# A change to a kernel

A Trainium2 kernel in raw Bass. Each change is traced through the code before it is run; then its result is given, and at the end why.

## The inputs

From the reference program:

~~~python
kernel_name = 'mk_gnn_resnorm_d1_gnn_r32_c59dbb'
_drawn_inputs = setup_inputs
def setup_inputs(seed: int=0):
    np.random.seed(seed)
    _w = jnp.asarray
    def _rec_inputs():
        import jax
        import jax.numpy as jnp
        _gk = jax.random.key(seed)
        x = -0.0003713 + 1 * jax.random.normal(jax.random.fold_in(_gk, 1), (3125, 256), jnp.float32)
        src = jax.random.randint(jax.random.fold_in(_gk, 2), (50000,), 0, 3125, jnp.int32)
        dst = jax.random.randint(jax.random.fold_in(_gk, 3), (50000,), 0, 3125, jnp.int32)
        _o = jnp.argsort(dst, stable=True)
        src = src[_o]
        dst = dst[_o]
        edge_type_8 = jax.random.randint(jax.random.fold_in(_gk, 12), (50000,), 0, 8, jnp.int32)
        return (x, src, dst, edge_type_8)
    x, src, dst, edge_type_8 = _rec_inputs()
    def _L0_gnn_setup():
        import jax, jax.numpy as jnp
        import numpy as np
        N, E = (50000, 25000)
        IN = HID = OUT = 256
        K = 3
        def _gcn_norm(edge_index, num_nodes):
            row, col = (edge_index[0], edge_index[1])
            deg = jax.ops.segment_sum(jnp.ones((edge_index.shape[1],), jnp.float32), col, num_segments=num_nodes)
            dis = jnp.where(deg > 0, jax.lax.rsqrt(jnp.maximum(deg, 1.0)), 0.0)
            return dis[row] * dis[col]
        def _tagconv(x, src, dst, norm, W, b):
            out = x @ W[0]
            h = x
            for k in range(1, K + 1):
                msg = norm[:, None] * h[src]
                h = jax.ops.segment_sum(msg, dst, num_segments=x.shape[0])
                out = out + h @ W[k]
            return out + b
        key = jax.random.key(seed)
        ks = jax.random.split(key, 9)
        s = 0.02
        return {'x': jax.random.normal(ks[0], (N, IN), dtype=jnp.float32), 'edge_index': jax.random.randint(ks[1], (2, E), 0, N, dtype=jnp.int32), 'edge_type': jax.random.randint(ks[2], (E,), 0, 8, dtype=jnp.int32), 'W1': jax.random.normal(ks[3], (K + 1, IN, HID), dtype=jnp.float32) * s, 'b1': jnp.zeros((HID,), dtype=jnp.float32), 'W2': jax.random.normal(ks[4], (K + 1, HID, HID), dtype=jnp.float32) * s, 'b2': jnp.zeros((HID,), dtype=jnp.float32), 'W3': jax.random.normal(ks[5], (K + 1, HID, OUT), dtype=jnp.float32) * s, 'b3': jnp.zeros((OUT,), dtype=jnp.float32)}
    _L0_gnn_all = _L0_gnn_setup()
    _L0_gnn_in = {k: v for k, v in _L0_gnn_all.items() if k in ('W1', 'b1', 'W2', 'b2', 'W3', 'b3')}
    del _L0_gnn_all
    return {'x': x, 'src': src, 'dst': dst, 'edge_type_8': edge_type_8, 'L0_gnn_W1': _L0_gnn_in['W1'], 'L0_gnn_b1': _L0_gnn_in['b1'], 'L0_gnn_W2': _L0_gnn_in['W2'], 'L0_gnn_b2': _L0_gnn_in['b2'], 'L0_gnn_W3': _L0_gnn_in['W3'], 'L0_gnn_b3': _L0_gnn_in['b3']}
def setup_inputs(seed=0):
    import zlib
    import numpy as np
    out = dict(_drawn_inputs(seed))
    spreads = {'L0_gnn_b1': (0.0, 0.544), 'L0_gnn_b2': (0.0, 0.1), 'L0_gnn_b3': (0.0, 0.1)}
    factors = {'L0_gnn_W1': 3.608}
    for name, (base, spread) in spreads.items():
        noise = np.random.default_rng([zlib.crc32(name.encode()), seed]).standard_normal(out[name].shape)
        drawn = base * np.exp(spread * noise) if base else spread * noise
        out[name] = jnp.asarray(drawn.astype(out[name].dtype))
    for name, factor in factors.items():
        out[name] = (out[name] * factor).astype(out[name].dtype)
    return out
~~~

## The kernel

This version passes the check below. Parts that the changes do not touch are left out, as marked.

~~~python
from contextlib import ExitStack
import concourse.bass as bass
from concourse import mybir
P = 128
N = 3125
E = 50000
F = 256
NT = 25
NP = NT * P
TAIL = N - (NT - 1) * P
GW = 11
NG = 285
BG = 95
NQ = 3
KEYS = NT * GW
WIN = 256
GRAN = 16
NR = 12
BV = 8
NO = 3
FAR = 10000.0
RB = 4
SC = 2048.0
SV = 16.0
EPS = 1e-5
XL = 2 * NT + 16
NCH = -(-E // P)
PT = 9
LOW = 2.0 ** -10
HIGH = 60000.0
AMAX = 87.5
NAM = 4 * NT
ALU = mybir.AluOpType
ACT = mybir.ActivationFunctionType
AX = mybir.AxisListType
F32 = mybir.dt.float32
F16 = mybir.dt.float16
F8 = mybir.dt.float8e4
I32 = mybir.dt.int32
I16 = mybir.dt.int16
U8 = mybir.dt.uint8
def rows(t):
    return P if t < NT - 1 else TAIL
def schedule():
    out = [("T", 0, 0), ("T", 0, 1)]
    for t in range(NT):
        if t + 2 < NT:
            out.append(("T", 0, t + 2))
        out.append(("P", 0, 3, t))
    for L in range(3):
# ... lines 51 to 63 left out
def general_path(nc, x, edges, Ws, bb, vd, out, A8, bank, cst, dg, w, g, lnb, identf, onesf, S, s_msg):
# ... lines 65 to 67 left out
    def take(n, dt=F32):
        v = region[:, at[0]:at[0] + 4 * n].bitcast(dt)
        at[0] += 4 * n
        return v
# ... lines 72 to 84 left out
    def op(name, fn, inc=1):
        line.append((name, fn, inc))
    def loop(fns, lp):
        line.append(("loop", fns, lp))
    def opened(e):
        e.sem_inc(S["s_ld"], 1)
        e.sem_inc(S["s_turn"], 1)
# ... lines 92 to 102 left out
    DG = bank[7]
    op("pe", lambda e: e.matmul(DG[:, 0:NT], oh[:, 0:P], oh[:, 0:NT], start=True, stop=False, skip_group_check=True))
    loops = [0]
    def deg_dve(e, i, n0):
        e.wait_ge(S["s_ld"], i + n0 + 1)
        e.tensor_scalar(oh[:, 0:P], iot[:, 0:P], dlo[:, bass.ds(i, 1)], None, ALU.is_equal)
        e.tensor_scalar(oh[:, P:P + NT], iot[:, 0:NT], dhi[:, bass.ds(i, 1)], None,
                        ALU.is_equal).then_inc(S["s_lp"], 1)
    def deg_pe(e, i, n0):
        e.wait_ge(S["s_lp"], i + n0 + 1)
        e.matmul(DG[:, 0:NT], oh[:, 0:P], oh[:, P:P + NT], start=False, stop=False,
                 skip_group_check=True).then_inc(S["s_ld"], 1)
    loop({"dve": deg_dve, "pe": deg_pe}, 0)
    op("dve", lambda e: e.tensor_copy(dg[:, 0, :], DG[:, 0:NT]))
# ... lines 117 to 128 left out
    def turned(t):
        for c in range(2):
            op("pe", lambda e, c=c: e.transpose(bank[6][:, c * P:(c + 1) * P], gt[:, c * P:(c + 1) * P],
                                                identf[:, :]))
        op("dve", lambda e: e.tensor_copy(gTs[:, :, t * P:(t + 1) * P],
                                          bank[6][:, 0:F].rearrange("p (c m) -> p c m", c=2)))
    def project(L, k, t, acc, first):
        for c in range(2):
            op("pe", lambda e, c=c: e.matmul(acc, gTs[:, c, t * P:(t + 1) * P], Wf[:, c, k, :],
                                             start=(first and c == 0), stop=False, skip_group_check=True))
    def v_out(t, acc, b):
        op("dve", lambda e: e.tensor_scalar(wt, acc, cst[:, 0, t:t + 1], None, ALU.mult))
        op("sp", lambda e: e.dma_start(vd[b][t * P:(t + 1) * P, :], wt), 16)
# ... lines 142 to 146 left out
    for L in range(3):
# ... lines 148 to 154 left out
        for k in (2, 1, 0):
            for q in range(NQ):
# ... lines 157 to 162 left out
                def hop_dve(e, i, n0, q=q):
                    e.wait_ge(S["s_ld"], i + n0 + 1)
                    e.tensor_copy(smi[:, 0:1], srcI[:, bass.ds(i, 1)])
                    e.tensor_scalar(sm[:, 0:1], dstF[:, bass.ds(i, 1)], float(-q * PT * P), None,
                                    ALU.add).then_inc(S["s_lp"], 1)
                    e.wait_ge(S["s_lp"], 2 * i + n0 + n0 - NCH + 1)
                    e.tensor_scalar(oh, iot, sm[:, 0:1], None, ALU.is_equal).then_inc(S["s_lp"], 1)
                def hop_pool(e, i, n0, ms=s_msg[loops[0] - 1], src=vd[(k + 1) % 2 if k < 2 else 1]):
                    e.wait_ge(S["s_lp"], 2 * i + n0 + n0 - NCH + 1)
                    e.sem_inc(S["s_pl"], 1)
                    e.indirect_dma_start(msg, None, src[:, :],
                                         bass.IndirectOffsetOnAxis(ap=smi[:, 0:1], axis=0)).then_inc(ms, 16)
                def hop_pe(e, i, n0, ms=s_msg[loops[0] - 1], tiles=tiles, accs=accs):
                    e.wait_ge(S["s_lp"], 2 * i + n0 + n0 - NCH + 2)
                    e.wait_ge(ms, i * 16 + 16)
                    for n, t in enumerate(tiles):
                        mm = e.matmul(accs[t], oh[:, n * P:(n + 1) * P], msg, start=False, stop=False,
                                      skip_group_check=True)
                    mm.then_inc(S["s_ld"], 1)
                loop({"dve": hop_dve, "pool": hop_pool, "pe": hop_pe}, loops[0])
                for t in tiles:
# ... lines 184 to 210 left out
    def run(eng, name):
        turn = 0
        for n, (who, fn, inc) in enumerate(line):
# ... lines 214 to 218 left out
            if who == "loop":
                if name in fn:
                    eng.wait_ge(S["s_turn"], turn)
                    with eng.Fori(0, NCH) as i:
                        fn[name](eng, i, inc * NCH)
                    if name == "pe":
                        eng.wait_ge(S["s_ld"], (inc + 1) * NCH + 1)
                        eng.sem_inc(S["s_turn"], 1)
                turn += 1
                continue
            if who == name:
                eng.wait_ge(S["s_turn"], turn)
                fn(eng).then_inc(S["s_turn"], inc)
            turn += inc
        eng.wait_ge(S["s_turn"], turn)
    return run
def groups_of(t):
    last = [-1] + [min(NG - 1, (P * (i + 1) - 1) // GW) for i in range(NT)]
    return list(range(last[t] + 1, last[t + 1] + 1)) if t < NT else []
def trailing(sched, empty, split):
    out = []
    held = None
# ... lines 241 to 244 left out
        L, k, t = it[1:]
# ... lines 246 to 264 left out
def bass_tag_gnn_layernorm(nc, x, table, heads, edges, Ws, bs, vd, degd, out):
    SCHED = schedule()
    pe_no, v_no, t_no = {}, {}, {}
    for it in SCHED:
        if it[0] == "T":
            t_no[it[1:]] = len(t_no)
        else:
            pe_no[it[1:]] = len(pe_no)
            if it[2] > 0:
                v_no[it[1:]] = len(v_no)
    p_of = {e: key for key, e in pe_no.items()}
    vbuf = {(L, k): (L + 3 - k) % 2 for L in range(3) for k in (3, 2, 1)}
    with ExitStack() as ctx:
        def sb(name, shape, dt):
            return ctx.enter_context(nc.sbuf_tensor(name, shape, dt))
        def ps(name, shape, dt):
            return ctx.enter_context(nc.psum_tensor(name, shape, dt))
        def sem(name):
            return ctx.enter_context(nc.semaphore(name))
        A8 = sb("A8", [P, NT, NP], F8)
        V = [sb(f"V{i}", [P, NT, 512], F16) for i in range(2)]
        gT = sb("gT", [P, NT, 2, 2, P], F16)
        Whl = sb("Whl", [P, 3, 2, 4, 512], F16)
        bb = sb("bb", [P, 3, F], F32)
        identf = sb("identf", [P, P], F32)
        KBk = sb("KBk", [P, 2 * NG], F32)
        KBb = sb("KBb", [P, 2 * NG + BV], F16)
        thS = sb("thS", [P, NQ + GW + 1], F32)
        cS = sb("cS", [P, NQ + GW + 1], F32)
        dgw = sb("dgw", [BG, NQ, GW], F32)
        dgT = sb("dgT", [NT, P], F32)
        iotaK = sb("iotaK", [P, KEYS + 1], F16)
        thr = sb("thr", [P, 2, NQ], F32)
        cnt = sb("cnt", [P, 4], F32)
        idx = sb("idx", [P, 4], I32)
        dg = sb("dg", [P, 8, NT], F32)
        cst = sb("cst", [P, 5, NT], F32)
        xr = sb("xr", [P, RB, F], F32)
        t1 = sb("t1", [P, RB, F], F32)
        t2 = sb("t2", [P, 2, F], F32)
        w = sb("w", [P, RB, F], F32)
        g = sb("g", [P, RB, F], F32)
        lnb = sb("lnb", [P, RB, 12], F32)
        wtmp = sb("wtmp", [P, F], F32)
        stat = sb("stat", [P, 12 * NT + 3], F32)
        ast = sb("ast", [P, NAM], F32)
        chk = sb("chk", [P, 40], F32)
        want = sb("want", [1, 4], F32)
        flag = sb("flag", [1, 2], I32)
        onesf = sb("onesf", [P, 2], F32)
        v1 = V[1][:, :, :].rearrange("p a b -> p (a b)")
        Wraw = v1[:, 0:4096].bitcast(F32).rearrange("p (m n) -> p m n", m=8)
        Wsc = v1[:, 4096:8192].bitcast(F32).rearrange("p (m n) -> p m n", m=8)
        w12 = Whl[:, 1:3, :, :, :].rearrange("p l c k n -> p (l c k n)")
        OB = w12[:, 0:NO * P * BV].rearrange("p (r j v) -> p r j v", r=NO, v=BV)
        OK = w12[:, 3072:3072 + NR * 276].rearrange("p (r e) -> p r e", r=NR)
        iotaB = w12[:, 7168:7168 + P * BV].rearrange("p (j v) -> p j v", v=BV)
        g1 = gT[:, :, :, :, :].rearrange("p a b c d -> p (a b c d)")
        H = g1[:, 0:6250].bitcast(I32)
        junk = g1[:, 6256:6256 + N]
        G = g1[:, 9472:9472 + 3072].bitcast(I32).rearrange("p (q s e) -> p q s e", q=NQ, s=2)
        tmi = w[:, 0:2, :]
        tmf = t1
        bank = [ps(f"pb{i}", [P, 512], F32) for i in range(8)]
        bank_of, free, user = {}, [0, 1, 2, 5, 6], {}
        for e, (L, k, t) in p_of.items():
            few = (L, k) == (0, 2) or (L, k) == (0, 3) and t >= NT - 4
            b = next(i for i in free if not few or i < 5)
            free.remove(b)
            free.append(b)
            bank_of[e] = b
            before = [f for f in range(e) if bank_of[f] == b]
            if before:
                user[e] = before[-1]
        last_init = max(e for e in range(NT) if bank_of[e] > 4)
        PB = [bank[bank_of[e]] for e in range(len(p_of))]
        TB = bank[3:5]
        BB = bank[5:7]
        names = ("s_h s_w s_b s_cst s_cnt s_idx s_gat s_wk s_ki s_kt s_kb s_oh s_vis s_ev s_ob s_dw s_dr s_dz s_dt s_wq s_wi s_deg s_dg s_sq s_cs "
                 "s_whi s_wp s_x s_ps s_a1 s_d1 s_a2 s_v s_gx s_g s_tp s_th s_tl s_z s_ln s_sd s_o s_dd s_st s_ck s_pk s_flag s_turn s_lp s_ld s_pl s_sg s_dl").split()
        S = {n: sem(n) for n in names}
        H16 = H.bitcast(I16).rearrange("p (n two) -> p n two", two=2)[:, :, 0]
        s_xl = [sem(f"s_xl{i}") for i in range(RB)]
        s_ol = [sem(f"s_ol{i}") for i in range(RB)]
        s_msg = [sem(f"s_msg{i}") for i in range(9 * NQ)]
        s_gl = [sem(f"s_gl{i}") for i in range(NQ)]
        block = ctx.enter_context(nc.Block())
        general = general_path(nc, x, edges, Ws, bb, vd, out, A8, bank, cst, dg, w, g, lnb, identf, onesf, S, s_msg)
        def ending(eng, name):
            eng.wait_ge(S["s_flag"], 1)
            bad = eng.value_load(flag[0:1, 0:1], min_val=0, max_val=1)
            with eng.If(bad != 0):
                general(eng, name)
        @block.sync
        def _(sp):
            def store(t):
                sp.wait_ge(S["s_o"], t + 1)
                sp.dma_start(out[t * P:t * P + rows(t), :], g[0:rows(t), t % RB, :]).then_inc(s_ol[t % RB], 16)
            sp.dma_start(H[0:BG, :], heads.rearrange("(a n) -> a n", a=1).broadcast_to([BG, N])).then_inc(S["s_h"], 16)
            for c in range(2):
                sp.dma_start(Wraw[:, 4 * c:4 * c + 4, :], Ws[0][:, c * P:(c + 1) * P, :].rearrange("k f n -> f k n"))\
                  .then_inc(S["s_w"], 16)
            for i in range(RB):
                sp.dma_start(xr[:, i, :], x[i * P:(i + 1) * P, :]).then_inc(s_xl[i], 16)
            for L in range(3):
                sp.dma_start(bb[:, L, :], bs[L].rearrange("(a n) -> a n", a=1).broadcast_to([P, F])).then_inc(S["s_b"], 16)
            sp.wait_ge(S["s_dw"], NQ)
            sp.dma_start(degd[0:NG * GW].rearrange("(q p w) -> p q w", q=NQ, w=GW), dgw[:, :, :])\
              .then_inc(S["s_dr"], 16)
            sp.wait_ge(S["s_dr"], 16)
            sp.wait_ge(S["s_dz"], 1)
            sp.dma_start(dgT[0:NT - 1, :], degd[0:(NT - 1) * P].rearrange("(a b) -> a b", b=P)).then_inc(S["s_dt"], 16)
            sp.dma_start(dgT[NT - 1:NT, 0:TAIL], degd[(NT - 1) * P:N].rearrange("(a b) -> a b", a=1))\
              .then_inc(S["s_dt"], 16)
            for i in range(RB, XL):
                if i < NT + RB:
                    sp.wait_ge(S["s_gx"], i - RB + 1)
                elif i < NT + 16 + RB:
                    sp.wait_ge(S["s_wq"], 3 * (i - RB - NT) + 3)
                else:
                    sp.wait_ge(S["s_z"], i - RB - NT - 16 + 1)
                if NT <= i < NT + 16:
                    L, c, k = 1 + (i - NT) // 8, (i - NT) // 4 % 2, (i - NT) % 4
                    sp.dma_start(xr[:, i % RB, :], Ws[L][k, c * P:(c + 1) * P, :]).then_inc(s_xl[i % RB], 16)
                    continue
                t = i if i < NT else i - NT - 16
                sp.dma_start(xr[0:rows(t), i % RB, :], x[t * P:t * P + rows(t), :]).then_inc(s_xl[i % RB], 16)
                if i - NT - 16 - RB >= 0:
                    store(i - NT - 16 - RB)
            for t in range(NT - RB, NT):
                store(t)
            for i in range(RB):
                sp.wait_ge(s_ol[i], 16 * len(range(i, NT, RB)))
            ending(sp, "sp")
        @block.gpsimd
        def _(pool):
            pool.memset(identf[:, :], 0.0).then_inc(S["s_cst"], 1)
            pool.iota(thr[:, 0, :], pattern=[[GW * BG, NQ]], base=0, channel_multiplier=GW,
                      allow_small_or_imprecise_dtypes=True).then_inc(S["s_cst"], 1)
            pool.iota(thr[:, 1, :], pattern=[[GW * BG, NQ]], base=5, channel_multiplier=GW,
                      allow_small_or_imprecise_dtypes=True).then_inc(S["s_cst"], 1)
            pool.iota(thS[:, 0:NQ], pattern=[[2 * GW * BG, NQ]], base=-1, channel_multiplier=2 * GW,
                      allow_small_or_imprecise_dtypes=True).then_inc(S["s_cst"], 1)
            pool.iota(thS[:, NQ:NQ + GW + 1], pattern=[[-2, GW + 1]], base=GW, channel_multiplier=0,
                      allow_small_or_imprecise_dtypes=True).then_inc(S["s_cst"], 1)
            pool.iota(iotaB, pattern=[[1, P], [0, BV]], base=0, channel_multiplier=0,
                      allow_small_or_imprecise_dtypes=True).then_inc(S["s_cst"], 1)
            pool.iota(iotaK[:, :], pattern=[[1, KEYS + 1]], base=-5, channel_multiplier=0,
                      allow_small_or_imprecise_dtypes=True).then_inc(S["s_cst"], 1)
            pool.memset(KBb[:, 2 * NG:2 * NG + BV], -1.0).then_inc(S["s_cst"], 1)
            pool.memset(dgT[:, :], 0.0).then_inc(S["s_dz"], 1)
            pool.memset(want[:, 0:1], float(E)).then_inc(S["s_cst"], 1)
            pool.memset(want[:, 1:2], 0.0).then_inc(S["s_cst"], 1)
            pool.memset(want[:, 2:3], 15.0).then_inc(S["s_cst"], 1)
            pool.memset(onesf[:, :], 1.0).then_inc(S["s_cst"], 1)
            pool.memset(A8[:, :, (NG - 1) * GW:NP], 0.0).then_inc(S["s_cst"], 1)
            pool.wait_ge(S["s_cst"], 1)
            pool.affine_select(out=identf[:, :], in_=identf[:, :], compare_op=ALU.not_equal, fill=1.0, base=0,
                               pattern=[[-1, P]], channel_multiplier=1).then_inc(S["s_cst"], 1)
            for q in range(NQ):
                pool.wait_ge(S["s_idx"], q + 1)
                pool.indirect_dma_start(G[0:BG, q, :, :].rearrange("p s e -> p (s e)"), None, table[:, :],
                                        bass.IndirectOffsetOnAxis(ap=idx[0:BG, q:q + 1], axis=0)).then_inc(s_gl[q], 16)
            pool.wait_ge(S["s_w"], 32)
            hl = Whl[:, 0].rearrange("p c k n -> p (c k) n")
            pool.tensor_scalar(Wsc, Wraw, SV * SC, None, ALU.mult).then_inc(S["s_wp"], 1)
            pool.wait_ge(S["s_whi"], 1)
            pool.wait_ge(S["s_wp"], 1)
            pool.tensor_scalar(Wraw, hl[:, :, 0:F], SC, None, ALU.mult).then_inc(S["s_wp"], 1)
            pool.wait_ge(S["s_wp"], 2)
            pool.tensor_tensor(hl[:, :, F:512], Wsc, Wraw, ALU.subtract).then_inc(S["s_wp"], 1)
            pool.wait_ge(S["s_cs"], 1)
            for t in range(NT):
                pool.wait_ge(s_xl[t % RB], 16 * (t // RB + 1))
                if t >= RB:
                    pool.wait_ge(S["s_tp"], t - RB + 1)
                pool.tensor_scalar(g[:, t % RB, :], xr[:, t % RB, :], cst[:, 2, t:t + 1], 0.0, ALU.mult,
                                   ALU.add).then_inc(S["s_gx"], 1)
            for i in range(16):
                L, c, k = 1 + i // 8, i // 4 % 2, i % 4
                raw = xr[:, (NT + i) % RB, :]
                pool.wait_ge(S["s_wi"], i + 1)
                pool.tensor_scalar(raw, raw, SV * SC, None, ALU.mult).then_inc(S["s_wq"], 1)
                pool.tensor_scalar(wtmp[:, :], Whl[:, L, c, k, 0:F], SC, None, ALU.mult).then_inc(S["s_wq"], 1)
                pool.wait_ge(S["s_wq"], 3 * i + 2)
                pool.tensor_tensor(Whl[:, L, c, k, F:512], raw, wtmp[:, :], ALU.subtract).then_inc(S["s_wq"], 1)
                pool.wait_ge(S["s_wq"], 3 * i + 3)
            ending(pool, "pool")
        @block.scalar
        def _(act):
            act.wait_ge(S["s_h"], 16)
            act.wait_ge(S["s_cst"], 5)
            for q in range(1, NQ):
                act.activation(V[0][0:BG, 7 * (q - 1):7 * q, :].rearrange("p a b -> p (a b)")[:, 0:N], H16[0:BG, :],
                               ACT.Sign, scale=-2.0, bias=thS[0:BG, q:q + 1],
                               accum_out=cS[0:BG, q:q + 1]).then_inc(S["s_sg"], 1)
            act.wait_ge(S["s_dl"], 1)
            for i in range(GW + 1):
                act.activation(V[0][0:BG, 14, 0:256] if i == 0 else V[0][0:BG, 14 + i // 2, 256 * (i % 2):][:, 0:256],
                               g[0:BG, 0, :], ACT.Sign, scale=2.0, bias=thS[0:BG, NQ + i:NQ + i + 1],
                               accum_out=cS[0:BG, NQ + i:NQ + i + 1]).then_inc(S["s_sg"], 1)
            act.wait_ge(S["s_w"], 32)
            act.activation(Whl[:, 0].rearrange("p c k n -> p (c k) n")[:, :, 0:F], Wraw, ACT.Copy,
                           scale=SV).then_inc(S["s_whi"], 1)
            act.wait_ge(S["s_cst"], 14)
            def columns(gi):
                n = min(GW, N - gi * GW)
                act.wait_ge(S["s_vis"], gi + 1)
                act.activation(A8[:, :, gi * GW:gi * GW + n],
                               BB[gi % 2][:, 0:KEYS].rearrange("p (a w) -> p a w", w=GW)[:, :, 0:n],
                               ACT.Copy, saturate=False).then_inc(S["s_ev"], 1)
            for gi in groups_of(0):
                columns(gi)
            act.wait_ge(S["s_dg"], 2)
            act.activation(dg[:, 2, :], dg[:, 1, :], ACT.Sqrt).then_inc(S["s_sq"], 1)
            act.wait_ge(S["s_cs"], 1)
            for it in trailing(SCHED, 1, 4):
                if it[0] == "B":
                    columns(it[1])
                    continue
                if it[0] == "T":
                    _, L, t = it
                    j = t_no[(L, t)]
                    act.wait_ge(S["s_tp"], j + 1)
                    act.activation(gT[:, t, :, 0, :], TB[j % 2][:, 0:F].rearrange("p (c m) -> p c m", c=2),
                                   ACT.Copy, scale=1.0 / SC).then_inc(S["s_th"], 1)
                    continue
                what, L, k, t = it
                e = pe_no[(L, k, t)]
                if what == "V":
                    v = v_no[(L, k, t)]
                    act.wait_ge(S["s_d1"], e + 1)
                    act.activation(V[vbuf[(L, k)]][:, t, 0:F], PB[e][:, 0:F], ACT.Copy,
                                   scale=1.0 / SC).then_inc(S["s_a2"], 1)
                    if (L, k) == (0, 1) and t < 16:
                        i = NT + t
                        act.wait_ge(s_xl[i % RB], 16 * (i // RB + 1))
                        act.wait_ge(S["s_vis"], NG)
                        act.activation(Whl[:, 1 + t // 8, t // 4 % 2, t % 4, 0:F], xr[:, i % RB, :], ACT.Copy,
                                       scale=SV).then_inc(S["s_wi"], 1)
                    continue
                act.wait_ge(S["s_ps"], e + 1)
                if e >= RB:
                    act.wait_ge(S["s_d1"], e - RB + 1)
                lo = PB[e][:, F:512]
                if k > 0:
                    sc = cst[:, 0, t:t + 1]
                elif L < 2:
                    sc = 1.0 / SV
                else:
                    sc = cst[:, 4, t:t + 1]
                act.activation(t1[:, e % RB, :], lo, ACT.Copy, scale=sc).then_inc(S["s_a1"], 1)
                if k == 0 and L == 2:
                    act.wait_ge(S["s_ln"], t + 1)
                    act.activation(lnb[:, t % RB, 8:9], lnb[:, t % RB, 7:8], ACT.Sqrt).then_inc(S["s_sd"], 1)
            ending(act, "act")
        @block.tensor
        def _(pe):
            pe.wait_ge(S["s_cst"], 14)
            def emptied(was):
                if was[1] > 0:
                    pe.wait_ge(S["s_v"], v_no[was] + 1)
                else:
                    pe.wait_ge(S["s_d1"], pe_no[was] + 1)
            def build(gi):
                if gi == len(groups_of(0)):
                    emptied(p_of[last_init])
                if gi >= 2:
                    pe.wait_ge(S["s_ev"], gi - 1)
                pe.wait_ge(S["s_ob"], 2 * gi // BV + 1)
                for k in range(2):
                    vis = 2 * gi + k
                    pe.wait_ge(S["s_oh"], vis + 1)
                    mm = pe.matmul(BB[gi % 2][:, 0:KEYS], OB[:, vis // BV % NO, :, vis % BV],
                                   OK[:, vis % NR, 0:KEYS], start=(k == 0), stop=(k == 1))
                mm.then_inc(S["s_vis"], 1)
            for q in range(NQ):
                pe.wait_ge(S["s_ki"], q + 1)
                if q:
                    pe.wait_ge(S["s_kb"], 2 * q)
                for m in range(4):
                    src = tmf[0:BG, 2 + m // 2, (m % 2) * P:(m % 2 + 1) * P]
                    mm = pe.transpose(bank[7][:, m * P:m * P + BG], src, identf[0:BG, 0:BG])
                mm.then_inc(S["s_kt"], 1)
            for gi in groups_of(0):
                build(gi)
            pe.wait_ge(S["s_dt"], 32)
            pe.transpose(bank[7][:, 0:NT], dgT[:, :], identf[0:NT, 0:NT]).then_inc(S["s_deg"], 1)
            pe.wait_ge(S["s_wp"], 3)
            for it in SCHED:
                if it[0] == "T":
                    _, L, t = it
                    j = t_no[(L, t)]
                    if L == 0:
                        pe.wait_ge(S["s_gx"], t + 1)
                    else:
                        pe.wait_ge(S["s_g"], j - NT + 1)
                    if j >= 2:
                        pe.wait_ge(S["s_tl"], j - 1)
                    for c in range(2):
                        mm = pe.transpose(TB[j % 2][:, c * P:(c + 1) * P], g[:, j % RB, c * P:(c + 1) * P],
                                          identf[:, :])
                    mm.then_inc(S["s_tp"], 1)
                    continue
                _, L, k, t = it
# ... lines 570 to 572 left out
                elif bank_of[e] > 4:
                    pe.wait_ge(S["s_ev"], len(groups_of(0)))
                if (L, k, t) == (0, 1, 0):
                    pe.wait_ge(S["s_ev"], NG)
                if (L, k, t) == (1, 3, 0):
                    pe.wait_ge(S["s_wq"], 48)
                if k == 3:
                    pe.wait_ge(S["s_tl"], t_no[(L, t)] + 1)
                acc = PB[e]
                for c in range(2):
                    pe.matmul(acc[:, :], gT[:, t, c, 0, :], Whl[:, L, c, k, :], start=(c == 0), stop=False,
                              skip_group_check=True)
                    mm = pe.matmul(acc[:, F:512], gT[:, t, c, 1, :], Whl[:, L, c, k, 0:F], start=False,
                                   stop=(k == 3 and c == 1), skip_group_check=True)
                if k < 3:
                    src = V[vbuf[(L, k + 1)]]
                    coming = groups_of(t + 1) if (L, k) == (0, 2) else []
                    if (L, k) == (0, 2):
                        pe.wait_ge(S["s_ev"], groups_of(t)[-1] + 1)
                    for a in range(NT):
                        if a % 2 == 0 and a // 2 < len(coming):
                            build(coming[a // 2])
                        if t == 0:
                            pe.wait_ge(S["s_v"], v_no[(L, k + 1, a)] + 1)
                        mm = pe.matmul(acc[:, :], A8[:, a, t * P:(t + 1) * P], src[:, a, :], start=False,
                                       stop=(a == NT - 1), skip_group_check=True)
                mm.then_inc(S["s_ps"], 1)
                if (L, k, t) == (2, 0, 13):
                    pe.wait_ge(S["s_ck"], 1)
                    pe.transpose(bank[7][0:15, 0:P], chk[:, 0:15], identf[:, :]).then_inc(S["s_pk"], 1)
                if (L, k, t) == (2, 0, 18):
                    pe.wait_ge(S["s_ck"], 2)
                    pe.matmul(bank[7][0:1, 128:130], onesf[:, 0:1], chk[:, 15:17], start=True, stop=True)
                    pe.matmul(bank[7][0:1, 130:131], onesf[0:15, 0:1], chk[0:15, 21:22], start=True,
                              stop=True).then_inc(S["s_pk"], 1)
            ending(pe, "pe")
        @block.vector
        def _(dve):
            dve.wait_ge(S["s_h"], 16)
            dve.wait_ge(S["s_cst"], 3)
            dve.tensor_scalar(junk[0:BG, :], H16[0:BG, :], thr[0:BG, 0, 0:1], None, ALU.is_lt, ALU.add,
                              accum_out=cnt[0:BG, 0:1]).then_inc(S["s_cnt"], 1)
            dve.wait_ge(S["s_cnt"], 1)
            dve.tensor_scalar(idx[0:BG, 0:1], cnt[0:BG, 0:1], -1.0, 0.0, ALU.add, ALU.max).then_inc(S["s_idx"], 1)
            for q in range(1, NQ):
                dve.wait_ge(S["s_sg"], q)
                dve.tensor_scalar(cnt[0:BG, q:q + 1], cS[0:BG, q:q + 1], float(N - 2), 0.0, ALU.add,
                                  ALU.max).then_inc(S["s_cnt"], 1)
# ... lines 621 to 623 left out
            def link(ins):
                nonlocal kk
                kk += 1
                ins.then_inc(S["s_wk"], 1)
                dve.wait_ge(S["s_wk"], kk)
            dve.wait_ge(S["s_cst"], 14)
            for q in range(NQ):
# ... lines 631 to 642 left out
                    dve.sem_inc(S["s_dl"], 1)
                link(dve.tensor_tensor(sq, dl, dl, ALU.mult))
                link(dve.tensor_scalar(t1[0:BG, 0, :], sq, 25.5, FAR, ALU.is_gt, ALU.mult))
                link(dve.scalar_tensor_tensor(t1[0:BG, 1, :], ai, float(GW), dl, ALU.mult, ALU.add))
                dve.tensor_tensor(t1[0:BG, 2, :], t1[0:BG, 0, :], t1[0:BG, 1, :], ALU.add).then_inc(S["s_ki"], 1)
                if q > 1:
                    dve.wait_ge(S["s_dw"], q - 1)
# ... lines 650 to 658 left out
                dve.tensor_copy(KBb[:, 2 * BG * q:2 * BG * (q + 1)].rearrange("p (e k) -> p k e", k=2),
                                kt[:, 2:4, 0:BG]).then_inc(S["s_kb"], 1)
            dve.wait_ge(S["s_sg"], NQ + GW)
            link(dve.tensor_tensor(cS[0:BG, 0:GW], cS[0:BG, NQ:NQ + GW], cS[0:BG, NQ + 1:NQ + GW + 1], ALU.subtract))
            dve.tensor_scalar(dgw[:, 0, :], cS[0:BG, 0:GW], 0.5, None, ALU.mult).then_inc(S["s_dw"], 1)
            def onehots(gi):
                if 2 * gi % BV == 0:
# ... lines 666 to 668 left out
                    if i >= NO:
                        dve.wait_ge(S["s_vis"], (i - NO + 1) * BV // 2)
                    dve.tensor_tensor(OB[:, i % NO, :, :], iotaB,
                                      KBb[:, BV * i:BV * (i + 1)].unsqueeze(1).broadcast_to([P, P, BV]),
                                      ALU.is_equal).then_inc(S["s_ob"], 1)
                for k in range(2):
                    vis = 2 * gi + k
                    if vis >= NR:
                        dve.wait_ge(S["s_vis"], (vis - NR) // 2 + 1)
                    dve.tensor_scalar(OK[:, vis % NR, 0:KEYS], iotaK[:, 0:KEYS], KBk[:, vis:vis + 1], None,
                                      ALU.is_equal).then_inc(S["s_oh"], 1)
# ... lines 680 to 682 left out
            def dl_(ins):
                nonlocal nd
                nd += 1
                ins.then_inc(S["s_dd"], 1)
                dve.wait_ge(S["s_dd"], nd)
            dve.wait_ge(S["s_deg"], 1)
            dve.tensor_copy(dg[:, 0, :], bank[7][:, 0:NT]).then_inc(S["s_dg"], 1)
# ... lines 690 to 702 left out
            dl_(dve.tensor_scalar(cst[:, 3, :], dg[:, 5, :], 2.0 / SV, None, ALU.mult))
            dve.tensor_scalar(cst[:, 4, :], dg[:, 5, :], 2.0 / (SV * SC), None, ALU.mult).then_inc(S["s_cs"], 1)
            dve.wait_ge(S["s_cs"], 1)
            dve.wait_ge(S["s_b"], 48)
            nst = nam = 0
            def largest(col, ap, axis):
                nonlocal nst
                dve.tensor_reduce(stat[:, col:col + 1], ap, axis, ALU.max,
                                  apply_absolute_value=True).then_inc(S["s_st"], 1)
                nst += 1
            def verdict(part):
                if part == 0:
                    verdict_maxima()
                elif part == 1:
                    verdict_ranges()
                else:
                    dve.wait_ge(S["s_pk"], 2)
                    dl_(dve.tensor_copy(chk[0:1, 24:27], bank[7][0:1, 128:131]))
                    dl_(dve.tensor_tensor(chk[0:1, 28:31], chk[0:1, 24:27], want[:, 0:3], ALU.not_equal))
                    dve.tensor_reduce(flag[:, 0:1], chk[0:1, 28:31], AX.X, ALU.max).then_inc(S["s_flag"], 1)
            def verdict_maxima():
                assert nam == NAM
                dve.wait_ge(S["s_st"], nst)
                dl_(dve.tensor_reduce(chk[:, 0:12], stat[:, 0:12 * NT].rearrange("p (m t) -> p m t", t=NT), AX.X,
                                      ALU.max))
                dl_(dve.tensor_copy(chk[:, 12:15], stat[:, 12 * NT:12 * NT + 3]))
                dl_(dve.tensor_reduce(chk[:, 15:16], dg[:, 0, :], AX.X, ALU.add))
                dl_(dve.tensor_reduce(chk[:, 17:18], ast[:, :], AX.X, ALU.max))
                dve.tensor_scalar(chk[:, 16:17], chk[:, 17:18], AMAX, None, ALU.is_ge).then_inc(S["s_ck"], 1)
            def verdict_ranges():
                dve.wait_ge(S["s_pk"], 1)
                dl_(dve.tensor_reduce(chk[0:15, 18:19], bank[7][0:15, 0:P], AX.X, ALU.max))
                dl_(dve.tensor_scalar(chk[0:15, 19:20], chk[0:15, 18:19], LOW, None, ALU.is_ge))
                dl_(dve.tensor_scalar(chk[0:15, 20:21], chk[0:15, 18:19], HIGH, None, ALU.is_le))
                dve.tensor_tensor(chk[0:15, 21:22], chk[0:15, 19:20], chk[0:15, 20:21],
                                  ALU.mult).then_inc(S["s_ck"], 1)
            for it in trailing(SCHED, 7, 9):
                if it[0] == "B":
                    onehots(it[1])
                    continue
                if it[0] == "T":
                    _, L, t = it
                    j = t_no[(L, t)]
                    dve.wait_ge(S["s_th"], j + 1)
                    dve.scalar_tensor_tensor(gT[:, t, :, 1, :], gT[:, t, :, 0, :], -SC,
                                             TB[j % 2][:, 0:F].rearrange("p (c m) -> p c m", c=2),
                                             ALU.mult, ALU.add).then_inc(S["s_tl"], 1)
                    if L:
                        largest(9 * NT + j, gT[:, t, :, 0, :], AX.XY)
                    continue
                what, L, k, t = it
                e = pe_no[(L, k, t)]
                hi = PB[e][:, 0:F]
                we = w[:, e % RB, :]
                if k > 0:
                    v = v_no[(L, k, t)]
                    vb = V[vbuf[(L, k)]]
                if what == "V":
                    dve.wait_ge(S["s_a2"], v + 1)
                    dve.scalar_tensor_tensor(vb[:, t, F:512], vb[:, t, 0:F], -SC, hi, ALU.mult,
                                             ALU.add).then_inc(S["s_v"], 1)
                    if (L, k) not in ((0, 3), (0, 2)):
                        largest(v, vb[:, t, 0:F], AX.X)
                    if (L, k) == (0, 1):
                        largest(9 * NT + t, gT[:, t, :, 0, :], AX.XY)
                        largest(v_no[(0, 2, t)], V[vbuf[(0, 2)]][:, t, 0:F], AX.X)
                    if (L, k) == (1, 1) and t < 3:
                        largest(12 * NT + t, Whl[:, t].rearrange("p c k n -> p (c k) n")[:, :, 0:F], AX.XY)
                    if k < 3 and L > 0 and nam < NAM:
                        a_, i_ = nam // 4, nam % 4
                        dve.tensor_reduce(ast[:, nam:nam + 1], A8[:, a_, 800 * i_:800 * i_ + 800].bitcast(U8), AX.X,
                                          ALU.max).then_inc(S["s_st"], 1)
                        nam += 1
                        nst += 1
                    continue
                if k > 0:
                    if (L, k) == (0, 1):
                        largest(v_no[(0, 3, t)], vb[:, t, 0:F], AX.X)
                    dve.wait_ge(S["s_a1"], e + 1)
                    dve.scalar_tensor_tensor(hi, hi, cst[:, 1, t:t + 1], t1[:, e % RB, :], ALU.mult,
                                             ALU.add).then_inc(S["s_d1"], 1)
                elif L < 2:
                    j = t_no[(L + 1, t)]
                    dve.wait_ge(S["s_a1"], e + 1)
                    dl_(dve.scalar_tensor_tensor(t2[:, t % 2, :], bb[:, L, :], cst[:, 2, t:t + 1],
                                                 t1[:, e % RB, :], ALU.mult, ALU.add))
                    dve.scalar_tensor_tensor(we, hi, SC / SV, t2[:, t % 2, :], ALU.mult,
                                             ALU.add).then_inc(S["s_d1"], 1)
                    dve.wait_ge(S["s_d1"], e + 1)
                    dve.wait_ge(S["s_tp"], j - RB + 1)
                    dve.tensor_scalar(g[:, j % RB, :], we, 0.0, None, ALU.max).then_inc(S["s_g"], 1)
                else:
                    i = NT + 16 + t
# ... lines 796 to 798 left out
                    r = rows(t)
                    dve.tensor_tensor(t2[:, t % 2, :], xr[:, i % RB, :], bb[:, 2, :], ALU.add).then_inc(S["s_z"], 1)
                    dve.wait_ge(S["s_a1"], e + 1)
                    dve.scalar_tensor_tensor(we, hi, cst[:, 3, t:t + 1], t1[:, e % RB, :], ALU.mult,
                                             ALU.add).then_inc(S["s_d1"], 1)
                    dve.wait_ge(S["s_d1"], e + 1)
                    dve.wait_ge(S["s_z"], t + 1)
                    dl_(dve.tensor_tensor(we, we, t2[:, t % 2, :], ALU.add))
                    ln = lnb[:, t % RB, :]
                    dl_(dve.bn_stats(ln[:, 0:6], we))
                    dl_(dve.bn_aggr(ln[:, 6:8], ln[:, 0:6]))
                    dve.tensor_scalar(ln[:, 7:8], ln[:, 7:8], EPS, None, ALU.add).then_inc(S["s_ln"], 1)
                    dve.wait_ge(S["s_sd"], t + 1)
                    dl_(dve.reciprocal(ln[:, 9:10], ln[:, 8:9]))
                    dl_(dve.scalar_tensor_tensor(ln[:, 10:11], ln[:, 9:10], ln[:, 7:8], ln[:, 8:9], ALU.mult, ALU.add))
# ... lines 814 to 817 left out
                    dve.tensor_scalar(g[:, t % RB, :], we, ln[:, 6:7], ln[:, 9:10], ALU.subtract,
                                      ALU.mult).then_inc(S["s_o"], 1)
            ending(dve, "dve")
def kernel(**inputs):
# ... lines 822 to 826 left out
    src = _np.asarray(inputs["src"])
# ... lines 828 to 840 left out
    ap = {k: nc.dram_tensor("in_" + k, v.shape, _mybir.dt.from_np(v.dtype), kind="ExternalInput").ap()
          for k, v in arrays.items()}
    out = nc.dram_tensor("out_0", (N, F), _mybir.dt.float32, kind="ExternalOutput").ap()
    degd = nc.dram_tensor("degd", (NG * GW,), _mybir.dt.float32, kind="Internal").ap()
    vd = [nc.dram_tensor(f"vd{i}", (NP, F), _mybir.dt.float32, kind="Internal").ap() for i in range(2)]
# ... lines 846 to 850 left out
~~~

## The check

Each version is built for the chip and then run in the instruction-level simulator with its race detector on. The run must end, and the outputs must be finite and agree with the reference within bounds. A version can fail by a data race, a semaphore race, a deadlock, NaN or inf, wrong values, a read of memory that it has not written, or a refusal by the build. The simulator fills memory that was never written with NaN and refuses most reads of bytes that still belong to an earlier tile. The race detector takes semaphore waits and drains, with what follows from them, as order. Queue order serves between TensorE's matmuls and transposes, except in the row-tile case below; on another engine it does not order a compute instruction's write after an earlier compute instruction's read, whatever the distance. It also counts as data races, when nothing orders them, two engines on one PSUM bank and 32-partition quadrant, reads included; two matmuls from different row tiles of one tiling mode into one bank and quadrant; and two Pool instructions in which different Q7 cores both read or both write the same 16 partitions, the cores being counted from each operand's start partition. A wait on an engine's compute instruction covers its earlier compute instructions. Most reads of SBUF or PSUM bytes last written under another tensor's name are refused, padding included.

## Change 1, to the kernel above

~~~diff
--- before.py
+++ after.py
@@ -15,7 +15,7 @@
 KEYS = NT * GW
 WIN = 256
 GRAN = 16
-NR = 12
+NR = 11
 BV = 8
 NO = 3
 FAR = 10000.0
@@ -23,6 +23,7 @@
 SC = 2048.0
 SV = 16.0
 EPS = 1e-5
+HALF = 64
 XL = 2 * NT + 16
 NCH = -(-E // P)
 PT = 9
@@ -283,17 +284,16 @@
             return ctx.enter_context(nc.semaphore(name))
         A8 = sb("A8", [P, NT, NP], F8)
         V = [sb(f"V{i}", [P, NT, 512], F16) for i in range(2)]
+        AT = sb("AT", [P, NP], F16)
         gT = sb("gT", [P, NT, 2, 2, P], F16)
         Whl = sb("Whl", [P, 3, 2, 4, 512], F16)
         bb = sb("bb", [P, 3, F], F32)
         identf = sb("identf", [P, P], F32)
         KBk = sb("KBk", [P, 2 * NG], F32)
-        KBb = sb("KBb", [P, 2 * NG + BV], F16)
         thS = sb("thS", [P, NQ + GW + 1], F32)
         cS = sb("cS", [P, NQ + GW + 1], F32)
         dgw = sb("dgw", [BG, NQ, GW], F32)
         dgT = sb("dgT", [NT, P], F32)
-        iotaK = sb("iotaK", [P, KEYS + 1], F16)
         thr = sb("thr", [P, 2, NQ], F32)
         cnt = sb("cnt", [P, 4], F32)
         idx = sb("idx", [P, 4], I32)
@@ -301,13 +301,11 @@
         cst = sb("cst", [P, 5, NT], F32)
         xr = sb("xr", [P, RB, F], F32)
         t1 = sb("t1", [P, RB, F], F32)
-        t2 = sb("t2", [P, 2, F], F32)
         w = sb("w", [P, RB, F], F32)
         g = sb("g", [P, RB, F], F32)
         lnb = sb("lnb", [P, RB, 12], F32)
-        wtmp = sb("wtmp", [P, F], F32)
-        stat = sb("stat", [P, 12 * NT + 3], F32)
-        ast = sb("ast", [P, NAM], F32)
+        stat = KBk[:, 0:12 * NT + 3]
+        ast = KBk[:, 320:320 + NAM]
         chk = sb("chk", [P, 40], F32)
         want = sb("want", [1, 4], F32)
         flag = sb("flag", [1, 2], I32)
@@ -318,6 +316,8 @@
         w12 = Whl[:, 1:3, :, :, :].rearrange("p l c k n -> p (l c k n)")
         OB = w12[:, 0:NO * P * BV].rearrange("p (r j v) -> p r j v", r=NO, v=BV)
         OK = w12[:, 3072:3072 + NR * 276].rearrange("p (r e) -> p r e", r=NR)
+        iotaK = w12[:, 6108:6108 + KEYS + 1]
+        KBb = w12[:, 6384:6384 + 2 * NG + BV]
         iotaB = w12[:, 7168:7168 + P * BV].rearrange("p (j v) -> p j v", v=BV)
         g1 = gT[:, :, :, :, :].rearrange("p a b c d -> p (a b c d)")
         H = g1[:, 0:6250].bitcast(I32)
@@ -341,8 +341,9 @@
         TB = bank[3:5]
         BB = bank[5:7]
         names = ("s_h s_w s_b s_cst s_cnt s_idx s_gat s_wk s_ki s_kt s_kb s_oh s_vis s_ev s_ob s_dw s_dr s_dz s_dt s_wq s_wi s_deg s_dg s_sq s_cs "
-                 "s_whi s_wp s_x s_ps s_a1 s_d1 s_a2 s_v s_gx s_g s_tp s_th s_tl s_z s_ln s_sd s_o s_dd s_st s_ck s_pk s_flag s_turn s_lp s_ld s_pl s_sg s_dl").split()
+                 "s_whi s_wp s_x s_ps s_a1 s_d1 s_a2 s_v s_gx s_g s_tp s_th s_tl s_z s_ln s_sd s_o s_dd s_st s_ck s_pk s_flag s_turn s_lp s_ld s_pl s_at s_sg s_dl").split()
         S = {n: sem(n) for n in names}
+        t2 = w[:, 2:4, :]
         H16 = H.bitcast(I16).rearrange("p (n two) -> p n two", two=2)[:, :, 0]
         s_xl = [sem(f"s_xl{i}") for i in range(RB)]
         s_ol = [sem(f"s_ol{i}") for i in range(RB)]
@@ -440,15 +441,22 @@
                     pool.wait_ge(S["s_tp"], t - RB + 1)
                 pool.tensor_scalar(g[:, t % RB, :], xr[:, t % RB, :], cst[:, 2, t:t + 1], 0.0, ALU.mult,
                                    ALU.add).then_inc(S["s_gx"], 1)
+            for t in range(NT):
+                pool.wait_ge(S["s_ev"], groups_of(t)[-1] + 1)
+                src = A8[0:HALF, NT - 1, t * P:(t + 1) * P]
+                pool.tensor_copy(AT[0:HALF, t * P:(t + 1) * P], src).then_inc(S["s_at"], 1)
+                pool.wait_ge(S["s_at"], 2 * t + 1)
+                pool.tensor_scalar(AT[HALF:P, t * P:(t + 1) * P], AT[0:HALF, t * P:(t + 1) * P], 1.0 / SC, 0.0, ALU.mult,
+                                   ALU.add).then_inc(S["s_at"], 1)
             for i in range(16):
                 L, c, k = 1 + i // 8, i // 4 % 2, i % 4
                 raw = xr[:, (NT + i) % RB, :]
                 pool.wait_ge(S["s_wi"], i + 1)
-                pool.tensor_scalar(raw, raw, SV * SC, None, ALU.mult).then_inc(S["s_wq"], 1)
-                pool.tensor_scalar(wtmp[:, :], Whl[:, L, c, k, 0:F], SC, None, ALU.mult).then_inc(S["s_wq"], 1)
+                pool.tensor_scalar(raw, raw, SV, 0.0, ALU.mult, ALU.add).then_inc(S["s_wq"], 1)
+                pool.wait_ge(S["s_wq"], 3 * i + 1)
+                pool.tensor_tensor(raw, raw, Whl[:, L, c, k, 0:F], ALU.subtract).then_inc(S["s_wq"], 1)
                 pool.wait_ge(S["s_wq"], 3 * i + 2)
-                pool.tensor_tensor(Whl[:, L, c, k, F:512], raw, wtmp[:, :], ALU.subtract).then_inc(S["s_wq"], 1)
-                pool.wait_ge(S["s_wq"], 3 * i + 3)
+                pool.tensor_scalar(Whl[:, L, c, k, F:512], raw, SC, 0.0, ALU.mult, ALU.add).then_inc(S["s_wq"], 1)
             ending(pool, "pool")
         @block.scalar
         def _(act):
@@ -494,7 +502,8 @@
                 if what == "V":
                     v = v_no[(L, k, t)]
                     act.wait_ge(S["s_d1"], e + 1)
-                    act.activation(V[vbuf[(L, k)]][:, t, 0:F], PB[e][:, 0:F], ACT.Copy,
+                    r = P if t < NT - 1 else HALF
+                    act.activation(V[vbuf[(L, k)]][0:r, t, 0:F], PB[e][0:r, 0:F], ACT.Copy,
                                    scale=1.0 / SC).then_inc(S["s_a2"], 1)
                     if (L, k) == (0, 1) and t < 16:
                         i = NT + t
@@ -594,8 +603,14 @@
                             build(coming[a // 2])
                         if t == 0:
                             pe.wait_ge(S["s_v"], v_no[(L, k + 1, a)] + 1)
-                        mm = pe.matmul(acc[:, :], A8[:, a, t * P:(t + 1) * P], src[:, a, :], start=False,
-                                       stop=(a == NT - 1), skip_group_check=True)
+                        if a < NT - 1:
+                            mm = pe.matmul(acc[:, :], A8[:, a, t * P:(t + 1) * P], src[:, a, :], start=False,
+                                           stop=False, skip_group_check=True)
+                            continue
+                        if (L, k) == (0, 2):
+                            pe.wait_ge(S["s_at"], 2 * t + 2)
+                        mm = pe.matmul(acc[:, 0:F], AT[:, t * P:(t + 1) * P], src[:, a, 0:F], start=False,
+                                       stop=True, skip_group_check=True)
                 mm.then_inc(S["s_ps"], 1)
                 if (L, k, t) == (2, 0, 13):
                     pe.wait_ge(S["s_ck"], 1)
@@ -753,15 +768,21 @@
                 what, L, k, t = it
                 e = pe_no[(L, k, t)]
                 hi = PB[e][:, 0:F]
-                we = w[:, e % RB, :]
+                we = w[:, t % 2, :]
                 if k > 0:
                     v = v_no[(L, k, t)]
                     vb = V[vbuf[(L, k)]]
                 if what == "V":
                     dve.wait_ge(S["s_a2"], v + 1)
-                    dve.scalar_tensor_tensor(vb[:, t, F:512], vb[:, t, 0:F], -SC, hi, ALU.mult,
+                    if t < NT - 1:
+                        lo, r = vb[:, t, F:512], P
+                    else:
+                        lo, r = vb[HALF:P, t, 0:F], HALF
+                    dve.scalar_tensor_tensor(lo, vb[0:r, t, 0:F], -SC, hi[0:r, :], ALU.mult,
                                              ALU.add).then_inc(S["s_v"], 1)
                     if (L, k) not in ((0, 3), (0, 2)):
+                        if t == NT - 1:
+                            dve.wait_ge(S["s_v"], v + 1)
                         largest(v, vb[:, t, 0:F], AX.X)
                     if (L, k) == (0, 1):
                         largest(9 * NT + t, gT[:, t, :, 0, :], AX.XY)
~~~

### Trace

1. The diff, in order.
 - `NR` 12 to 11: ring `OK`.
 - `HALF = 64`: new constant.
 - New `AT` [P, 3200] F16. `KBb`, `iotaK`, `t2`, `wtmp`, `stat`, `ast` lose their own tensors.
 - `stat` = `KBk` columns 0..302, `ast` = 320..419. `iotaK` and `KBb` become views of `w12`. `t2` = `w[:, 2:4]`. Semaphore `s_at` is added.
 - Pool: a loop of 25 fills `AT`. The weight split is redone in place in `raw`, and one wait goes.
 - Act: tile 24 of V is written on partitions 0..63 only.
 - PE: block a=24 uses `AT` and columns 0:F, with a wait on `s_at`.
 - DVE: `we` uses `t % 2`. The low part of tile 24 goes to partitions 64..127, with one added wait.

2. Space. A8 80000, V 51200, AT 6400, gT 25600, Whl 24576, bb 3072, identf 512, KBk 2280, thS and cS 120, dgw 132, dgT 512, thr 24, cnt and idx 32, dg 800, cst 500, four rings 16384, lnb 192, chk 160, the rest 32. The sum is 212528 bytes, against about 212992 usable. The removed tensors were 1156+552+2048+1024+1212+400 = 6392, so growth is 8 bytes before padding. Rounding each tensor to 32 bytes gives 212704 now and 212768 before, so it fits.

3. Views in `w12` (8192 elements). `OB` is 0..3071, `OK` 3072..3072+11*276-1 = 6107, `iotaK` 6108..6383, `KBb` 6384..6961, `iotaB` from 7168. Nothing overlaps. Writers: Pool's iota and tail memset, and DVE's `tensor_copy` for `KBb` 0..569, all under the name Whl. Does the Whl rewrite for layers 1 and 2 destroy them early? Act writes after `act.wait_ge(S["s_vis"], NG)`. PE's build 284 waited for `s_oh` 570 and `s_ob` 568//8+1 = 72, so every read by `onehots` is behind that wait.

4. `NR` = 11. vis 11 overwrites slot 0 and waits `s_vis` >= (11-11)//2+1 = 1, after group 0. vis 12 (slot 1, old vis 1) waits 1, also group 0. vis 569 replaces 558 and waits 280, group 279. The odd ring is safe from overwrite. Run-ahead falls: vis 2gi+1 now needs group gi-5 built, where gi-6 sufficed. A deadlock needs DVE to place a sixth one-hot group ahead of work that PE awaits before those builds. That placement is in `trailing` and `schedule`, partly left out, so it stays open.

5. `stat` over `KBk`. The first write is `largest(v_no[(0, 3, t)], ...)` at (0,1,0), columns 0 on. `KBk[:, vis:vis+1]` must be finished, and program order on DVE is not enough. The last builds, groups_of(24), sit inside P(0,2,23): at most 12 builds, at a = 0, 2, ..., 22. DVE's `dve.wait_ge(S["s_a1"], e + 1)` for (0,2,23) follows Act's `s_ps` wait, which follows those matmuls, which waited for `s_oh`. All reads are ordered before the write. `ast` comes later, and 303 columns end below 320.

6. `we` and `t2`. Tile t uses `w` slot t%2 and `t2` slot 2+t%2, so the two never meet. Slot 0 is written at t=0 and read by the `s_g` or `s_o` op; t=2 writes it again. Between them, `dl_` at t=1 and later waits on a later DVE instruction, which covers that read. `t2` at t=2 follows t=0's `s_d1` wait, or in the last layer the `dl_` on `we`. `tmi` lies in slots 0 and 1, long finished. Whether left-out preparation lines use `t2` is not visible.

7. `AT` on Pool. At t=0 the wait is `s_ev` >= 12; t=24 waits 285. The copy reads `A8[0:64, 24, ...]`, columns written by Act or by the memset from 3124, which `s_cst` 14 orders through Act. The copy makes `s_at` 2t+1; the shift waits for it, then writes partitions 64..127, making 2t+2. PE waits 2t+2 in (0,2,t), up to 50. All 3200 columns are filled on both halves.
 Do differing Q7 cores clash? The shift has core 0 writing partitions 64..79, where a 128-partition op uses core 4. Earlier `g` ops are covered by the shift's wait on the copy behind them. Later `raw` ops wait on `s_wi` 1: Act raises it after `s_d1` of (0,1,0), behind PE's (0,2,24), which waited `s_at` 50. Successive copies and shifts map cores alike. That closes.

8. Can Pool's new loop lock up? PE at (0,2,t) already waits `s_ev` of groups_of(t)[-1]+1, exactly what Pool needs. Weights move behind the loop, but `s_wi` first rises at (0,1), after it. SP's reload waits on `s_wq` as before.

9. Weight split. `raw` becomes W*SV, minus the high part, times SC: the old (W*SV*SC - hi*SC). Waits 3i+1 and 3i+2 order each in-place step. The removed 3i+3 wait guarded `wtmp`, which is gone; the next trip uses another `xr` slot, and SP waits 3i+3 before reloading.

10. Tile 24 of V. Act writes [0:64, 24, 0:F]; DVE waits `s_a2` and writes [64:128, 24, 0:F] from partitions 0..63. Inputs are one SBUF and one PSUM operand, both starting at partition 0, so the two-SBUF-input hang does not arise. The output's start differs from the inputs'; the Trainium skill's hold rule judges outputs apart from inputs, so this is a shifted write. PE waits `s_v` for a=24, so both halves have landed. The old low half in F:512 has no reader left.
 `largest` reads all 128 partitions after the added `s_v` wait. For (0,3) and (0,2) it comes much later, behind `s_a1` waits that passed PE's `s_v` waits. Overwriting waits on `s_d1` through Act and then `s_a2`, after that reading.

11. Arithmetic of block 24. Rows 3072..3124 are 53, so 64 covers them; the rest of A8's rows there are zero. The old form added A·hi to columns 0:F and A·lo to F:512, and lo carries factor SC. Now A·hi + (A/2048)·lo goes to 0:F. A8's short mantissa times 2^-11 stays exact in F16 for counts. Low values are bounded by about |hi|, so the range verdict does not move.

12. Accumulation. The final matmul covers only 0:F with `stop=True`, so F:512 ends without stop. The Trainium skill says last_mm has no observable effect, and `skip_group_check=True` is set. `start=(c == 0)` still covers the whole bank once.

13. Weighing. No certain fault was found. The riskiest new access is Pool's cross-half write of `AT`, closed by `pe.wait_ge(S["s_at"], 2 * t + 2)` and the `s_wi` chain. The open point is the shorter one-hot ring against the unseen interleaving, a possible deadlock. The forecast is a pass.

Verdict before the run: it passes the check (chance of passing: 77 in 100).

### Result

The version passed the check.

## Why change 1 passed

A near version failed with a data race:

~~~text
RaceCondition: Single-core race (core 0)
READ(V0) without proper synchronization with prior op WRITE(V0) which is DVE instruction #987, but this READ is only synchronized with DVE instructions through #986.
Prior Instruction I-17568 : DVE TensorScalarPtr wait:S[s_a2]>=75 out=[dt.float16@V0_set+831488:[[12800, 64], [1, 256]]] in=[dt.float16@V0_set+12288:[[12800, 64], [1, 256]], -2048, dt.float32@pb2_set:[[512, 64], [1, 256]]] op0=AluOpType.mult reverse0=False op1=AluOpType.add reverse1=False apply_transpose=False is_tensor_scalar_addr=False is_scalar_tensor_tensor=True is_tensor_tensor_scan=False negate_second_output=False  update:S[s_v]++1
[cut]
~~~

From that version to this one:

~~~diff
--- before.py
+++ after.py
@@ -782,4 +782,6 @@
                                              ALU.add).then_inc(S["s_v"], 1)
                     if (L, k) not in ((0, 3), (0, 2)):
+                        if t == NT - 1:
+                            dve.wait_ge(S["s_v"], v + 1)
                         largest(v, vb[:, t, 0:F], AX.X)
                     if (L, k) == (0, 1):
~~~

Tile 24 now keeps its low part in partitions 64 to 127 of the same columns as its high part: `lo, r = vb[HALF:P, t, 0:F], HALF`. The maximum taken directly afterwards, `largest(v, vb[:, t, 0:F], AX.X)`, reads all 128 partitions of those columns, so it now reads what the preceding DVE instruction wrote. Before the change that instruction wrote `F:512`, which the maximum does not read, and Act's write of `0:F` was covered by the `s_a2` wait.

The line that keeps it right is `dve.wait_ge(S["s_v"], v + 1)` under `if t == NT - 1:`. The near version lacks exactly that pair of lines. Its message names DVE instruction #987, with `wait:S[s_a2]>=75`, so v is 74, which is (0,1,24) in V0. Its output offset 831488 is 64*12800 + 12288, that is partition 64, tile 24. The reader is cut from the message; the repair, which adds a wait directly before that `largest`, the next DVE read of V0, points to it as the read ordered only through #986.

The rule is the check's: semaphore waits and drains, with what follows from them, make order, and on VectorE queue order alone does not order a compute instruction's read after an earlier compute instruction's write. The Trainium skill's VectorE page agrees that the DRAIN after each op does not make a read after a write on this engine safe, and names the semaphore as one cure. Any effect on a chip is not run.

The trace in hindsight. Step 10 decided it: it saw that `largest` "reads all 128 partitions after the added `s_v` wait" and closed the access that the near version fails on. Step 13 ranked Pool's write of `AT` as riskier; the near version's run points to the DVE read instead.

Step 5's "at most 12 builds, at a = 0, 2, ..., 22" holds only as a loose bound: groups_of(24) is 280 to 284, five builds, at a = 0, 2, 4, 6, 8. Its ordering conclusion stands.

Step 4 left the deadlock over the shorter one-hot ring open on `trailing` and `schedule`, and step 6 left open a use of `t2` in left-out lines. The pass settles both for this checker. No second fault was named.

To carry over. When a change moves a Vector write into bytes that the next Vector instruction reads, check for a semaphore wait on the write between them, even though the earlier layout needed none.
